# A change to a kernel

A Trainium2 kernel in raw Bass. Each change is traced through the code before it is run; then its result is given, and at the end why.

## The inputs

From the reference program:

~~~python
kernel_name = 'mk_adaln_ffn_d1_seqx_r2_6d2b80'
~~~

The reference program's inputs, by name, type and shape:

~~~text
x: float32 [4, 1024, 1024]
cond_2048: float32 [4, 1024]
L0_cond_W_ih: float32 [1024, 3072]
L0_cond_W_hh: float32 [1024, 3072]
L0_cond_b_ih: float32 [3072]
L0_cond_b_hh: float32 [3072]
L0_ffn_ln_gamma: float32 [1024]
L0_ffn_ln_beta: float32 [1024]
L0_ffn_spline_bases: float32 [64, 16, 16]
L0_ffn_spline_slopes: float32 [64, 16, 16]
L0_ffn_output_scale: float32 [64]
~~~

## The kernel

This version passes the check below. Parts that the changes do not touch are left out, as marked.

~~~python
import math
import concourse.bass as bass
from concourse import mybir
from contextlib import ExitStack
F32 = mybir.dt.float32
F16 = mybir.dt.float16
BF16 = mybir.dt.bfloat16
I32 = mybir.dt.int32
ALU = mybir.AluOpType
ACT = mybir.ActivationFunctionType
AX = mybir.AxisListType
BATCH, SEQ, D = 4, 1024, 1024
P = 128
KB = D // P
CHUNKS = 16
LEN = SEQ // CHUNKS
TOKENS = BATCH * SEQ
SETS = 2
COLS = CHUNKS // SETS * BATCH
QUARTERS = P // COLS
QF = D // QUARTERS
JB = QF // COLS
QW = 3 * QF
RZ = 2 * QF
RECORD = QW + QF
POS = SETS * COLS
WARM_HEADS = 24
WARM_FULL = 20
WARM = WARM_HEADS + WARM_FULL
TILES = LEN // 2
W_SCALE, S_SCALE = 1024.0, 256.0
UNSCALE = 1.0 / (W_SCALE * S_SCALE)
SUM_SCALE = 16.0
TOLERANCE = 2.0 ** -20
DIFF_BOUND = 2.0 ** -8
DIFF_FROM = LEN - WARM_FULL
DIFF_TILE = DIFF_FROM // 2
EARLY = DIFF_TILE - 4
ENDS_TILES = ((0, EARLY), (EARLY, TILES - 2), (TILES - 2, TILES))
ENDS_STEPS = 15
ENDS_MOST = max(b - a for a, b in ENDS_TILES)
NT = 64
SLICE = D // NT
GRID = 16
# ... lines 45 to 50 stand in the diff
BW = TOKENS // NBLK
TB = BW // P
CW = 512
CBLOCKS = 3 * D // CW
KX = 2
XPARTS = KB // KX
PIECES = CBLOCKS * XPARTS
ACCS = CBLOCKS * TB
BANKS = 8
AHEAD = 2 * XPARTS
EARLY_BLOCKS = NBLK - 1
# ... lines 62 to 70 left out
def input_product(nc, ctx, t, W_ih, W_hh, b_ih, b_hh, xT, gi_dram, slopes, gamma, beta, gamma_t, beta_t,
                  out_scale, sign_dram, x_rows, hs_dram, late_w):
    def sb(name, shape, dt=F32):
        return ctx.enter_context(nc.sbuf_tensor(name, shape, dt))
    def sem(name):
        return ctx.enter_context(nc.semaphore(name))
# ... lines 77 to 82 left out
    bias_row = t["bias_row"]
# ... lines 84 to 87 left out
    acc = [ctx.enter_context(nc.psum_tensor(f"acc{i}", [P, CW], F32)) for i in range(BANKS)]
    sign_b = t["late_ring"][:].rearrange("p r a f -> p (r a f)").bitcast(F32)[:, 0:D]
    STAGES = 4
    stages = [wstage[:, 0], wstage[:, 1], xstage[:, 4:4 + KX], xstage[:, 6:6 + KX]]
    w_loaded = [sem(f"w_loaded{i}") for i in range(STAGES)]
    def stage_of(j):
        if j < PIECES:
            return j % 2, j // 2 + 1
        turn, at = divmod(j - PIECES, STAGES)
# ... lines 97 to 111 left out
    with nc.Block() as block:
        @block.sync
        def _(sp):
            def load_w(j, src, m):
                at, times = stage_of(j)
# ... lines 117 to 124 left out
            def load_x(n, k):
                at = 0 if isinstance(n, int) and n == EARLY_BLOCKS else n * BW + BW
# ... lines 127 to 194 left out
        def split_w_hi(act, j, m):
            at, times = stage_of(j)
# ... lines 197 to 305 left out
        def _(pe):
            def products(u, e, ks):
                cb, tb = divmod(e, TB)
                for k in ks:
# ... lines 310 to 313 left out
                    last = nc.tensor.matmul(acc[e % BANKS][:], hi, wl, start=False, stop=k == KB - 1)
# ... lines 315 to 320 left out
            for kp in range(XPARTS):
                pe.wait_ge(w_lo_ready, kp + 1)
                pe.wait_ge(x_lo_ready, kp + 1)
                for e in range(TB):
                    last = products(0, e, range(kp * KX, (kp + 1) * KX))
# ... lines 326 to 340 left out
TILE_UNIT, CLUSTER_UNIT = 64, 272
ROW_SCALE, ROW_ID, ROW_EXT, ROW = 2 * SLICE, 2 * SLICE + 1, 2 * SLICE + 2, 2 * SLICE + 4
def split_exactly(engine, eng, parts, left, src, step):
    step(engine.tensor_copy(parts[0], src))
    step(engine.tensor_tensor(left[0], src, parts[0], ALU.subtract))
# ... lines 346 to 352 stand in the diff
        return ctx.enter_context(nc.semaphore(name))
    def set_sems(name):
        return [sem(f"{name}_{'ab'[s]}") for s in range(SETS)]
    def slot_sems(name):
        return [[sem(f"{name}_{'ab'[s]}{u}") for u in range(2)] for s in range(SETS)]
    w_hi, w_lo, h, hi, flag = t["w_hi"], t["w_lo"], t["h"], t["hi"], t["flag"]
    x_late, bias_row, late_ring = t["x_keep"], t["bias_row"], t["late_ring"]
    late_out = sb("late_out", [P, TB, CW])
    rows_room = x_late[:].rearrange("p a k n -> p (a k n)").bitcast(F32)
    h_tok, xhat, signed = (rows_room[:, i * D:(i + 1) * D] for i in range(3))
# ... lines 363 to 367 left out
    at = ENDS_MOST * (NT + SLICE)
    batch_ends = out_room[:, at:at + 2 * NT].rearrange("p (e t) -> p e t", e=2)
    scores, tkeys, keys, hit_ids = (out_room[:, at + i * NT:at + (i + 1) * NT] for i in range(2, 6))
    hit = out_room[:, at + 6 * NT:at + 6 * NT + NT // 2].bitcast(F16)
    tok_ends = out_room[:, at + 7 * NT:at + 7 * NT + 2 * ENDS_MOST].rearrange("p (e i) -> p e i", e=2)
    pick_now = out_room[:, at + 7 * NT + 2 * ENDS_MOST:at + 7 * NT + 2 * ENDS_MOST + SLICE]
    x_now = out_room[:, at + 8 * NT:at + 8 * NT + SLICE]
    affine_left = xhat[0:NT, D // 2:D // 2 + 4 * SLICE].rearrange("t (a f) -> t a f", a=2)
    bias_room = bias_row[:].rearrange("p q f -> p (q f)")
# ... lines 377 to 382 stand in the diff
    sums = sb("sums", [P, SETS, QW])
    saved_in = [[gi[:, s, u, 0:QW].bitcast(F16).rearrange("p (a f) -> p a f", a=2) for u in range(2)] for s in range(SETS)]
    warm_state = sb("warm_state", [P, SETS, 2, QF])
# ... lines 386 to 391 left out
    z_old = sb("z_old", [P, SETS, QF])
    base = t["base"]
    new_n = n_sum
# ... lines 395 to 414 stand in the diff
    rstd, shift, hits_t = t["rstd"], t["shift"], t["hits_t"]
# ... lines 416 to 422 stand in the diff
    warm_state_loaded, h_stored = (slot_sems(n) for n in ("warm_state_loaded", "h_stored"))
    rz_done, n_done = set_sems("rz_done"), set_sems("n_done")
    rz_sum_ready, hn_ready, rn_ready, n_sum_ready, z_old_ready, new_n_ready, h_ready, turned = (
# ... lines 426 to 432 left out
    curves_loaded, split_step = sem("curves_loaded"), sem("split_step")
    h0_loaded, start_shifted, start_step, gap_step, gap_ready, gap_summed, pass_judged, first_judged = (
        sem(n) for n in ("h0_loaded", "start_shifted", "start_step", "gap_step", "gap_ready", "gap_summed",
                         "pass_judged", "first_judged"))
    y_begun, y_added, h_tok_loaded, sum_ready, mean_ready, square_ready, var_ready, rstd_ready, shift_ready = (
        sem(n) for n in ("y_begun", "y_added", "h_tok_loaded", "sum_ready", "mean_ready", "square_ready", "var_ready",
                         "rstd_ready", "shift_ready"))
    xhat_ready, scaled_ready, signed_ready, signs_ready, hit_ready, tile_id_ready, hit_turned, hit_t_ready, affine_ready = (
        sem(n) for n in ("xhat_ready", "scaled_ready", "signed_ready", "signs_ready", "hit_ready", "tile_id_ready", "hit_turned",
                         "hit_t_ready", "affine_ready"))
    wait_carrier = sem("wait_carrier2")
    late_loaded = t["late_loaded"]
    late_free, late_stored = ([sem(f"{n}{i}") for i in range(TB)] for n in ("late_free", "late_stored"))
# ... lines 446 to 451 stand in the diff
        return p * TILES + i + WARM // 2
    def steps_to(it, u):
# ... lines 454 to 459 stand in the diff
        return 1 - s
    def whole(rows, tile):
        return rows[one(tile)].rearrange("o q p f -> (o q p) f")
    def flat(ap):
        return ap.rearrange("p j f -> p (j f)")
    def passes(eng, body):
        body(0, True)
        eng.wait_ge(pass_judged, 1)
        eng.sem_inc(wait_carrier, 1)
        with eng.If(eng.value_load(flag[0:1, 0:1], min_val=0, max_val=P) > 0):
            with eng.Fori(1, CHUNKS + 1) as p:
                with eng.If(eng.value_load(flag[0:1, 0:1], min_val=0, max_val=P) > 0):
                    body(p, False)
                    eng.wait_ge(pass_judged, p + 1)
                    eng.sem_inc(wait_carrier, 1)
    with nc.Block() as block:
        def pe_products(s, w, state, first, closing):
            for bank, a, b in ((rz_bank[s], 0, RZ), (n_bank[s], RZ, QW)):
                for j in range(JB):
                    for q in range(QUARTERS):
                        last = nc.tensor.matmul(bank[q * COLS:(q + 1) * COLS, 0:b - a], state[:, s, j], w[:, j, q * QW + a:q * QW + b],
# ... lines 481 to 483 left out
        def pe_step(pe, it, u, seeds, mode=FULL):
# ... lines 485 to 506 left out
        def pe_run(pe, it, u, seeds, mode=FULL, after=(None, None)):
            for s in pe_step(pe, it, u, seeds, mode):
                if after[s]:
                    after[s]()
        def pe_late(pe, cb, k):
            pe.wait_ge(late_loaded[k % RING], cb * (KB // RING * 16) + (k // RING * 16 + 16))
            wh, wl = late_ring[:, k % RING, 0], late_ring[:, k % RING, 1]
            for tb in range(TB):
# ... lines 515 to 521 left out
                last = nc.tensor.matmul(late_acc[tb], x_hi, wl, start=False, stop=k == KB - 1)
                if k == KB - 1:
                    last.then_inc(late_done, 1)
            if k < KB - 1:
                last.then_inc(late_used, 1)
        def pe_turn(pe, T):
# ... lines 528 to 533 stand in the diff
            pe.sem_inc(wait_carrier, 1)
            for i in range(a, b):
                for part in range(3):
                    last = nc.tensor.matmul(affine[:, i], hits_t[:, i], t["affine_parts"][:, part], start=part == 0, stop=part == 2)
            last.then_inc(affine_ready, 1)
        @block.tensor
        def _(pe):
            pe.sem_inc(hit_turned, 1)
            def heads(cb):
                for i in range(LATE_STEPS):
                    pe_run(pe, cb * 2 + i // 2, i % 2, 1, HEADS,
                           after=tuple((lambda k=i * SETS + s: pe_late(pe, cb, k)) for s in range(SETS)))
# ... lines 546 to 550 left out
            def one_pass(p, first):
                seeds = p + 2
# ... lines 553 to 558 left out
                def tile(i, ends=None):
                    pe_run(pe, pair_of(p, i), 0, seeds, after=(ends, None))
                    pe_run(pe, pair_of(p, i), 1, seeds, after=(None, lambda: pe_turn(pe, p * TILES + i - 1)))
                with pe.Fori(2, DIFF_TILE - 2 if first else TILES) as i:
                    tile(i)
                if first:
# ... lines 565 to 581 stand in the diff
            pe_spline(pe)
        def act_step(act, it, u, s, turns, mode=FULL, after_gates=None, after_tanh=None):
            n = steps_to(it, u)
            if mode == DIFFS:
                act.wait_ge(rz_done[s], n)
                nc.scalar.activation(rz[:, s], rz_bank[s], ACT.Sigmoid, scale=UNSCALE).then_inc(rz_ready[s], 1)
                nc.scalar.activation(not_z[:, s], rz_bank[s][:, QF:RZ], ACT.Sigmoid, scale=-UNSCALE).then_inc(not_z_ready[s], 1)
            else:
                act.wait_ge(rz_sum_ready[s], n)
                nc.scalar.activation(rz[:, s], sums[:, s, 0:RZ], ACT.Sigmoid).then_inc(rz_ready[s], 1)
                nc.scalar.activation(not_z[:, s], sums[:, s, QF:RZ], ACT.Sigmoid, scale=-1.0).then_inc(not_z_ready[s], 1)
            if after_gates:
                after_gates()
            act.wait_ge(n_sum_ready[s], n)
            nc.scalar.activation(n_act[:, s], n_sum[:, s], ACT.Tanh).then_inc(n_ready[s], 1)
            if after_tanh:
                after_tanh()
            if mode not in (DIFFS, LAST):
                act.wait_ge(turned[s], n + turns)
                nc.scalar.activation(hi[:, s], h_turned[:, s], ACT.Copy, scale=S_SCALE).then_inc(hi_ready[s], 1)
# ... lines 602 to 613 left out
        def act_sum(act, T):
            act.wait_ge(h_tok_loaded, T * 16)
            nc.scalar.activation(xhat[:], h_tok[:], ACT.Copy, accum_out=row_sum[:]).then_inc(sum_ready, 1)
        def act_squares(act, T):
            act.wait_ge(sum_ready, T)
            nc.scalar.activation(neg_mean[:], row_sum[:], ACT.Copy, scale=-1.0 / D).then_inc(mean_ready, 1)
            act.wait_ge(mean_ready, T)
            nc.scalar.activation(xhat[:], h_tok[:], ACT.Square, bias=neg_mean[:], accum_out=square_sum[:]).then_inc(square_ready, 1)
        def act_normalise(act, T, tile):
            act.wait_ge(shift_ready, T)
            nc.scalar.activation(xhat[:], h_tok[:], ACT.Identity, bias=shift[:, one(tile)], scale=rstd[:, one(tile)])\
              .then_inc(xhat_ready, 1)
# ... lines 626 to 631 stand in the diff
                                 scale=SUM_SCALE / (W_SCALE * S_SCALE))\
              .then_inc(hit_t_ready, 1)
        @block.scalar
# ... lines 635 to 640 stand in the diff
                        act_step(act, cb * 2 + i // 2, i % 2, s, 0, HEADS)
            for tb in range(TB):
                act.wait_ge(late_free[tb], CBLOCKS + 1)
            for s in range(SETS):
# ... lines 645 to 650 left out
            def one_pass(p, first):
                turns = p + 1
                if first:
                    act.wait_ge(rows_split, 5)
                for s in range(SETS):
# ... lines 656 to 659 left out
                    act.wait_ge(turned[s], steps_to(pair_of(p, -1), 1) + turns)
                    nc.scalar.activation(hi[:, s], h_turned[:, s], ACT.Copy, scale=S_SCALE).then_inc(hi_ready[s], 1)
# ... lines 662 to 664 left out
                def tile(i, modes, routed):
                    it, T = pair_of(p, i), p * TILES + i
                    def gates(u, s, then=None):
                        def after():
                            if modes[u * s] in (DIFFS, LAST):
                                act_diff(act, it - 1 if (u, s) == (0, 0) else it, u if s else 1 - u, 1 - s)
# ... lines 671 to 678 stand in the diff
                tile(1, (FULL, FULL), False)
                with act.Fori(2, DIFF_TILE - 1 if first else TILES) as i:
                    tile(i, (FULL, FULL), True)
                if first:
                    tile(DIFF_TILE - 1, (FULL, LAST), True)
                    with act.Fori(DIFF_TILE, TILES) as i:
# ... lines 685 to 696 stand in the diff
            dve.wait_ge(late_done, cb * TB + (tb + 1))
            dve.sem_inc(wait_carrier, 1)
            dve.wait_ge(late_stored[tb], cb * 16 + 16)
            dve.sem_inc(wait_carrier, 1)
            nc.vector.scalar_tensor_tensor(out=late_out[:, tb], in0=late_acc[tb], scalar=UNSCALE, in1=bias_room[:, bass.ds(cb * CW, CW)],
                                           op0=ALU.mult, op1=ALU.add).then_inc(late_free[tb], 1)
        def dve_step(dve, it, u, s, seeds, mode=FULL, after_sums=None, after_old=None):
            n = steps_to(it, u)
            h_old, h_new = h[:, s, 1 - u], h[:, s, u]
            if mode == DIFFS:
                dve.wait_ge(n_done[s], n)
                dve.wait_ge(rz_ready[s], n)
                nc.vector.scalar_tensor_tensor(out=rn[:, s], in0=n_bank[s][:, 0:QF], scalar=UNSCALE, in1=rz[:, s, 0:QF],
                                               op0=ALU.mult, op1=ALU.mult).then_inc(rn_ready[s], 1)
# ... lines 711 to 760 left out
            if mode == KEPT:
                dve.wait_ge(saved_hi_ready[s], it * 2 + (u + 1 - WARM_HEADS))
                nc.vector.scalar_tensor_tensor(out=saved[:, s, 1], in0=sums[:, s], scalar=SUM_SCALE, in1=saved[:, s, 0],
                                               op0=ALU.mult, op1=ALU.subtract).then_inc(saved_lo_ready[s], 1)
        def dve_low(dve, s, n):
            dve.wait_ge(hi_ready[s], n)
            nc.vector.scalar_tensor_tensor(out=lo[:, s], in0=h_turned[:, s], scalar=S_SCALE, in1=hi[:, s],
                                           op0=ALU.mult, op1=ALU.subtract).then_inc(lo_ready[s], 1)
        def dve_signed(dve, T):
            dve.wait_ge(xhat_ready, T)
# ... lines 771 to 777 stand in the diff
                dve.wait_ge(route_step, T * ROUTE_STEPS + (done[0] - ROUTE_STEPS))
# ... lines 779 to 788 stand in the diff
                out=by_cluster(keys), in0=csums[:].rearrange("p (c o) -> p c o", o=1).broadcast_to([P, CLUSTERS, PER_CLUSTER]),
                scalar=float(CLUSTER_UNIT), in1=by_cluster(tkeys), op0=ALU.mult, op1=ALU.add), done)
            assert step(nc.vector.tensor_reduce(best[:], keys[:], AX.X, ALU.max), done) == ROUTE_STEPS
            dve.wait_ge(hit_kept, T)
            dve.wait_ge(hit_turned, T)
            nc.vector.tensor_scalar(hit, keys[:], best[:], None, ALU.is_equal).then_inc(hit_ready, 1)
            nc.vector.scalar_tensor_tensor(out=hit_ids[:], in0=keys[:], scalar=best[:], in1=t["tile_ids"][:],
                                           op0=ALU.is_equal, op1=ALU.mult, accum_out=tile_id[:]).then_inc(tile_id_ready, 1)
        def dve_ends(dve, p, batch, part):
            a, b = ENDS_TILES[batch]
            n = b - a
            done = p * (len(ENDS_TILES) * ENDS_STEPS) + batch * ENDS_STEPS
            def step(k, ins):
                ins.then_inc(ends_step, 1)
                dve.wait_ge(ends_step, done + k)
# ... lines 804 to 836 left out
        def _(dve):
# ... lines 838 to 862 left out
            def begin(p, first):
                last = steps_to(pair_of(p, -1), 1)
# ... lines 865 to 880 left out
                for s in moved:
                    dve.wait_ge(turned[s], last + (p + 1))
                    dve_low(dve, s, last + (p + 2))
            def one_pass(p, first):
                seeds = p + 2
                begin(p, first)
                for u in range(2):
                    for s in range(SETS):
                        dve_step(dve, pair_of(p, 0), u, s, seeds)
                def tile(i, modes, routed, ends=None):
                    it, T = pair_of(p, i), p * TILES + i
                    dve_step(dve, it, 0, 0, seeds, modes[0])
# ... lines 893 to 905 stand in the diff
                if first:
                    tile(DIFF_TILE - 2, (FULL, FULL), True, 0)
                    tile(DIFF_TILE - 1, (FULL, LAST), True, 2)
                    with dve.Fori(DIFF_TILE, TILES) as i:
                        tile(i, (DIFFS, DIFFS), True)
                    for s in range(SETS):
                        dve.sem_inc(lo_ready[s], WARM_FULL + 1)
# ... lines 913 to 924 stand in the diff
                dve_ends(dve, p, 1, 0)
                dve.wait_ge(start_step, p + 2)
                dve.wait_ge(start_shifted, p * 64 + 128)
                nc.vector.tensor_tensor(gap_all[:], next_start[:], h_start[:], ALU.subtract).then_inc(gap_step, 1)
                dve.wait_ge(gap_step, p * 2 + 1)
                nc.vector.tensor_reduce(gap[:], gap_all[:], AX.XY, ALU.max, apply_absolute_value=True).then_inc(gap_step, 1)
                dve.wait_ge(gap_step, p * 2 + 2)
                if first:
                    for s in range(SETS):
                        dve.wait_ge(diff_seen[s], WARM_FULL + 1)
                    nc.vector.tensor_scalar(gap_beyond[:], gap[:], TOLERANCE, None, ALU.is_gt).then_inc(first_judged, 1)
                    nc.vector.tensor_tensor(diff_both[:], diff_norm2[:, 0], diff_norm2[:, 1], ALU.add).then_inc(first_judged, 1)
                    dve.wait_ge(first_judged, 2)
                    nc.vector.tensor_reduce(diff_worst[:], diff_both[:], AX.X, ALU.max).then_inc(first_judged, 1)
                    dve.wait_ge(first_judged, 3)
                    nc.vector.scalar_tensor_tensor(out=gap_over[:], in0=diff_worst[:], scalar=(DIFF_BOUND * S_SCALE) ** 2,
                                                   in1=gap_beyond[:], op0=ALU.is_gt, op1=ALU.max).then_inc(gap_ready, 1)
# ... lines 942 to 951 stand in the diff
                    dve_ends(dve, p, 2, part)
            passes(dve, one_pass)
            dve_spline(dve)
        def pool_scale(pool, T, tile):
            pool.wait_ge(square_ready, T)
            pool.sem_inc(wait_carrier, 1)
            nc.gpsimd.tensor_scalar(var_eps[:], square_sum[:], 1.0 / D, LN_EPS, ALU.mult, ALU.add).then_inc(var_ready, 1)
            pool.wait_ge(var_ready, T)
            nc.gpsimd.tensor_tensor(rstd[:, one(tile)], var_eps[:], t["neg_half"][:], ALU.pow).then_inc(rstd_ready, 1)
            pool.wait_ge(rstd_ready, T)
            nc.gpsimd.tensor_tensor(shift[:, one(tile)], neg_mean[:], rstd[:, one(tile)], ALU.mult).then_inc(shift_ready, 1)
        def pool_add(pool, T, tile):
            pool.wait_ge(h_tok_loaded, T * 16)
            pool.wait_ge(y_begun, T * 16)
            pool.sem_inc(wait_carrier, 1)
            pool.dma_start(whole(y_rows, tile), whole(hs_dram, tile), accum_op=ALU.add, max_dma_last_dim=4096)\
              .then_inc(y_added, 16)
        def pool_keep(pool, T, tile):
            pool.wait_ge(tile_id_ready, T)
            nc.gpsimd.tensor_tensor(row_f[:], tile_id[:], t["token_row"][:, one(tile)], ALU.add).then_inc(row_known, 1)
            pool.wait_ge(row_known, T * 2 - 1)
            pool.sem_inc(wait_carrier, 1)
            nc.gpsimd.tensor_copy(row_now[:], row_f[:]).then_inc(row_known, 1)
            nc.gpsimd.tensor_copy(t["row_i"][:, one(tile)], row_f[:])
            nc.gpsimd.tensor_copy(hits[:, one(tile)].rearrange("p o t -> p (o t)"), hit).then_inc(hit_kept, 1)
            pool.wait_ge(row_known, T * 2)
            pool.wait_ge(pick_kept, T)
            pool.sem_inc(wait_carrier, 1)
            for now, rows in ((pick_now, hs_dram), (x_now, x_rows)):
                pool.indirect_dma_start(out=now[:], out_offset=None,
                                        in_=rows.rearrange("i q p (k j) -> (i q p k) j", j=SLICE),
                                        in_offset=bass.IndirectOffsetOnAxis(ap=row_now[:, 0:1], axis=0)).then_inc(picked, 16)
        def pool_pick(pool, T, tile):
            pool.wait_ge(picked, T * 32)
            pool.sem_inc(wait_carrier, 1)
            nc.gpsimd.tensor_tensor(base[:, one(tile)].rearrange("p o j -> p (o j)"), x_now[:], pick_now[:], ALU.add)
            nc.gpsimd.tensor_copy(t["picks"][:, one(tile)].rearrange("p o j -> p (o j)"), pick_now[:]).then_inc(pick_kept, 1)
        @block.gpsimd
        def _(pool):
            pool.sem_inc(hit_kept, 1)
            pool.sem_inc(pick_kept, 1)
            done = [0]
            def step(ins):
# ... lines 995 to 1001 stand in the diff
                split[0] += 1
                ins.then_inc(rows_split, 1)
# ... lines 1004 to 1009 stand in the diff
                    pool_add(pool, T, i - 1)
                    if kept:
                        pool_keep(pool, T - 1, i - 2)
                    pool_scale(pool, T, i - 1)
# ... lines 1014 to 1021 stand in the diff
                pool_add(pool, T, TILES - 1)
                pool_pick(pool, T - 1, TILES - 2)
                pool_keep(pool, p * TILES + TILES, TILES - 1)
                pool_pick(pool, p * TILES + TILES, TILES - 1)
# ... lines 1026 to 1031 left out
        def gi_used(sp, it, s, u, kept=False):
# ... lines 1033 to 1056 left out
        def store_h(sp, it, tile, s, u):
            sp.wait_ge(h_ready[s], steps_to(it, u))
            sp.sem_inc(wait_carrier, 1)
            at = (u * SETS + main_set(s)) * COLS
# ... lines 1061 to 1082 left out
        def _(sp):
# ... lines 1084 to 1088 left out
            def heads(cb, last):
                for i in range(LATE_STEPS):
                    for s in range(SETS):
# ... lines 1092 to 1094 left out
                        if k < KB - RING or not last:
                            if k < KB - 1:
                                sp.wait_ge(late_used, cb * (KB - 1) + (k + 1))
# ... lines 1098 to 1101 left out
                for tb in range(TB):
                    sp.wait_ge(late_free[tb], cb + 2)
                    sp.sem_inc(wait_carrier, 1)
                    sp.dma_start(gi_dram[tb * P:(tb + 1) * P, bass.ds(cb * CW, CW)], late_out[:, tb]).then_inc(late_stored[tb], 16)
            with sp.Fori(0, CBLOCKS - 1) as cb:
# ... lines 1107 to 1112 stand in the diff
                store_state(sp, WARM_HEADS // 2 - 1, s, 1)
            with sp.Fori(WARM_HEADS // 2, WARM // 2 - 1) as it:
                for u in range(2):
                    for s in range(SETS):
# ... lines 1117 to 1120 left out
            def one_pass(p, first):
# ... lines 1122 to 1158 left out
                def rows(i, load):
                    def after(s, u):
# ... lines 1161 to 1177 left out
def spline(nc, ctx, t, y_slices):
    room = t["w_lo"][:].rearrange("p k n -> p (k n)")
    taken = [0]
    def sb(name, shape, dt=F32):
        halves = math.prod(shape[1:]) * (1 if dt == BF16 else 2)
        flat = room[0:shape[0], taken[0]:taken[0] + halves].bitcast(dt)
        taken[0] += (halves + 15) // 16 * 16
        dims = "abc"[:len(shape) - 1]
        return flat.rearrange(f"p ({' '.join(dims)}) -> p {' '.join(dims)}", **dict(zip(dims, shape[1:])))
    def sem(name):
        return ctx.enter_context(nc.semaphore(name))
# ... lines 1189 to 1210 left out
    GROUPS, at = [], 0
    while at < TILES:
        GROUPS.append((at, min(at + (3 if len(GROUPS) % 2 else 4), TILES)))
        at = GROUPS[-1][1]
# ... lines 1215 to 1218 left out
    ends_turned, row_step, rows_split, tok_ready, tok_known, curve_ready, curve_used = (
        sem(n) for n in ("ends_turned", "row_step", "rows_split2", "tok_ready", "tok_known", "curve_ready", "curve_used"))
    math_step, delta_ready, added, ends_ready = (sem(n) for n in ("math_step", "delta_ready", "added", "ends_ready"))
    def curves_of(g):
        a, b = GROUPS[g]
        first = 4 * (g % 2)
        return curve_bank[:, first:first + b - a].rearrange("p i (j c g) -> p (i j) c g", c=2, g=GRID)
    def pe_spline(pe):
# ... lines 1227 to 1252 left out
    def dve_spline(dve):
        done = [0]
        def step(ins):
            done[0] += 1
            ins.then_inc(math_step, 1)
            dve.wait_ge(math_step, done[0])
# ... lines 1259 to 1266 left out
        def cells(n):
            a, b = CELLS[n]
            s = slice(a, b)
            scale, tile_id, low, high = (per_tok[:, s, f] for f in range(4))
# ... lines 1271 to 1290 left out
        def choose(g):
# ... lines 1292 to 1299 left out
            base, slope = (curve[:, :, c, 0].rearrange("p (i j) -> p i j", j=SLICE) for c in range(2))
# ... lines 1301 to 1304 left out
            nc.vector.tensor_tensor(delta[:, s], t["base"][:, s], delta[:, s], ALU.add).then_inc(delta_ready, 1)
# ... lines 1306 to 1310 left out
    def pool_spline(pool):
# ... lines 1312 to 1318 left out
def constants(nc, t):
    made = t["const_made"]
    with nc.Block() as block:
        @block.gpsimd
        def _(pool):
            nc.gpsimd.memset(t["ident"][:], 0.0).then_inc(made, 1)
            pool.wait_ge(made, 1)
            nc.gpsimd.affine_select(out=t["ident"][:], in_=t["ident"][:], compare_op=ALU.not_equal, fill=1.0, base=0,
                                    pattern=[[-1, P]], channel_multiplier=1)
            nc.gpsimd.memset(t["ident_sum"][:], 0.0).then_inc(made, 1)
            pool.wait_ge(made, 2)
# ... lines 1330 to 1335 stand in the diff
            nc.gpsimd.iota(t["tile_ids"][:], pattern=[[P * QSLICES, QUARTERS], [1, QSLICES]], base=0, channel_multiplier=0,
                           allow_small_or_imprecise_dtypes=True)
            nc.gpsimd.iota(t["token_row"][:], pattern=[[P * NT, TILES]], base=0, channel_multiplier=QSLICES,
# ... lines 1339 to 1341 left out
def program(nc, xT, x_rows, h0, W_ih, W_hh, b_ih, b_hh, gamma, beta, gamma_t, beta_t, slopes, tables, out_scale, y):
    gi_dram = nc.dram_tensor("gi_scratch", [TOKENS, 3 * D], F32, kind="Internal").ap()
    sums_dram = nc.dram_tensor("sums_scratch", [WARM_FULL, SETS, P, RECORD], F32, kind="Internal").ap()
    states_dram = nc.dram_tensor("states_scratch", [WARM_FULL + 1, SETS, P, QF], F32, kind="Internal").ap()
    hs_dram = nc.dram_tensor("hs_scratch", [TILES, QUARTERS, P, QF], F32, kind="Internal").ap()
    late_w = nc.dram_tensor("late_w_scratch", [KB, P, CBLOCKS, 2, CW], F16, kind="Internal").ap()
    sign_dram = nc.dram_tensor("sign_scratch", [NT, SLICE], F32, kind="Internal").ap()
    with ExitStack() as ctx:
        shapes = {
            "w_hi": ([P, KB, 3 * D], F16), "w_lo": ([P, KB, 3 * D], F16),
            "h": ([P, SETS, 2, QF], F32), "hi": ([P, SETS, JB, COLS], F16),
            "flag": ([1, 1], I32), "bias_hn": ([P, QF], F32),
            "gamma_s": ([P, D], F32), "beta_s": ([P, D], F32),
            "ident": ([P, P], F32), "ident_sum": ([P, P], F16), "ones": ([P, P], F32), "neg_half": ([P, 1], F32),
# ... lines 1356 to 1362 stand in the diff
        t["gi_loaded"] = [[ctx.enter_context(nc.semaphore(f"gi_loaded_{'ab'[s]}{u}")) for u in range(2)] for s in range(SETS)]
        t["late_loaded"] = [ctx.enter_context(nc.semaphore(f"late_loaded{i}")) for i in range(RING)]
        t["const_made"] = ctx.enter_context(nc.semaphore("const_made"))
# ... lines 1366 to 1370 left out
        t["base"] = ctx.enter_context(nc.sbuf_tensor("base", [P, TILES, SLICE], F32))
        t["banks"] = ctx.enter_context(nc.psum_tensor("banks", [P, BANKS, 512], F32))
# ... lines 1373 to 1375 left out
        t["affine_parts"] = ctx.enter_context(nc.sbuf_tensor("affine_parts", [NT, 3, 2 * SLICE], BF16))
        t["records"] = t["picks"]
        t["ends"] = ctx.enter_context(nc.sbuf_tensor("ends", [P, 2, NT], F32))
        t["hits_t"] = t["late_ring"][0:NT].rearrange("t r a f -> t (r a f)").bitcast(BF16).rearrange("t (i p) -> t i p", p=P)
# ... lines 1380 to 1386 stand in the diff
    import concourse.bacc as bacc
    from concourse.bass_utils import run_bass_kernel_spmd
    def lay(a):
# ... lines 1390 to 1418 left out
~~~

## The check

Each version is built for the chip and then run in the instruction-level simulator with its race detector on. The run must end, and the outputs must be finite and agree with the reference within bounds. A version can fail by a data race, a semaphore race, a deadlock, NaN or inf, wrong values, a read of memory that it has not written, or a refusal by the build. The simulator fills memory that was never written with NaN and refuses most reads of bytes that still belong to an earlier tile.

## Change 1, to the kernel above

~~~diff
--- before.py
+++ after.py
@@ -45,6 +45,7 @@
 PER_CLUSTER = 8
 CLUSTERS = NT // PER_CLUSTER
 QSLICES = QF // SLICE
+BLOCK_SLICES = P // SLICE
 LN_EPS = 1e-5
 BIG = 1e30
 NBLK = 8
@@ -346,7 +347,8 @@
     step(engine.tensor_copy(parts[1], left[0]))
     step(engine.tensor_tensor(left[1], left[0], parts[1], ALU.subtract))
     return engine.tensor_copy(parts[2], left[1])
-def recurrence(nc, ctx, t, h0, gi_dram, sums_dram, states_dram, hs_dram, x_rows, y_rows, tables, late_w, pe_spline, dve_spline, pool_spline):
+def recurrence(nc, ctx, t, h0, gi_dram, sums_dram, states_dram, hs_dram, x_rows, y_rows, tables, late_w, gamma, beta, sign_dram,
+               pe_spline, dve_spline, pool_spline):
     def sb(name, shape, dt=F32):
         return ctx.enter_context(nc.sbuf_tensor(name, shape, dt))
     def sem(name):
@@ -377,6 +379,9 @@
     saved = bias_room[:, 0:SETS * QW].bitcast(F16).rearrange("p (s a f) -> p s a f", s=SETS, a=2)
     hits = bias_room[:, SETS * QW:SETS * QW + TILES * NT // 2].bitcast(BF16).rearrange("p (i t) -> p i t", t=NT)
     signs = bias_room[:, SETS * QW + TILES * NT // 2:SETS * QW + TILES * NT // 2 + D // 2].bitcast(BF16)
+    feature_cols = sb("feature_cols", [P, 3, KB])
+    score_w = t["score_w"]
+    signs_t = signs.rearrange("p (k n) -> p k n", n=P)
     lo = sb("lo", [P, SETS, JB, COLS], F16)
     h_turned = sb("h_turned", [P, SETS, JB, COLS])
     gi = t["gi"]
@@ -395,20 +400,12 @@
     old_less = sums[:, :, 0:QF]
     diff = [sums[:, s, RZ:RZ + QF // 2].bitcast(F16) for s in range(SETS)]
     gap_all = rn
-    gap = sb("gap", [P, 1])
-    gap_over = sb("gap_over", [P, 1])
-    gap_beyond = sb("gap_beyond", [P, 1])
+    column = sb("column", [P, 11])
+    (gap, gap_over, gap_beyond, diff_worst, row_sum, neg_mean, square_sum, var_eps, best, tile_id, row_f) = (
+        column[:, i:i + 1] for i in range(11))
     diff_norm2 = sb("diff_norm2", [P, SETS, WARM_FULL + 1])
     diff_both = sb("diff_both", [P, WARM_FULL + 1])
-    diff_worst = sb("diff_worst", [P, 1])
-    row_sum = sb("row_sum", [P, 1])
-    neg_mean = sb("neg_mean", [P, 1])
-    square_sum = sb("square_sum", [P, 1])
-    var_eps = sb("var_eps", [P, 1])
     csums = sb("csums", [P, CLUSTERS])
-    best = sb("best", [P, 1])
-    tile_id = sb("tile_id", [P, 1])
-    row_f = sb("row_f", [P, 1])
     row_now = sb("row_now", [P, 1], I32)
     ends_hit = bias_room[:, 0:ENDS_MOST * NT].rearrange("p (i t) -> p i t", t=NT)
     curves, *curves_left = (a[0:NT, 0:2 * SLICE * GRID] for a in (xhat, signed, h_tok))
@@ -416,7 +413,10 @@
     banks = t["banks"]
     rz_bank = [banks[:, s] for s in range(SETS)]
     n_bank = [banks[:, SETS + s] for s in range(SETS)]
-    hit_bank, misc_bank = banks[:, 4], banks[:, 5]
+    hit_bank = banks[:, 4]
+    score_bank, gap_bank = hit_bank[:, 2 * P:2 * P + NT], hit_bank[:, 3 * P:3 * P + 1]
+    row_bank = [banks[:, 5 + g] for g in range(2)]
+    assert EARLY * 2 * SLICE >= 512
     affine = banks[:, 6:8].rearrange("p b f -> p (b f)").rearrange("p (i f) -> p i f", f=2 * SLICE)
     late_acc = [banks[:, 4 + tb] for tb in range(TB)]
     gi_loaded = t["gi_loaded"]
@@ -446,6 +446,10 @@
     late_used, late_done = sem("late_used"), sem("late_done")
     row_known, hit_kept, picked, pick_kept = (sem(n) for n in ("row_known", "hit_kept", "picked", "pick_kept"))
     route_step, rows_split, ends_step = sem("route_step"), sem("rows_split"), sem("ends_step")
+    scores_ready = sem("scores_ready")
+    rows_turned, half_signs = ([sem(f"{n}{g}") for g in range(2)] for n in ("rows_turned", "half_signs"))
+    TURN_FROM = DIFF_TILE - 1
+    TURNED = TILES - TURN_FROM + 1
     ROUTE_STEPS = 5
     FULL, HEADS, KEPT, DIFFS, LAST = range(5)
     def pair_of(p, i):
@@ -454,6 +458,8 @@
         return it * 2 + (u + 1)
     def from_diffs(it):
         return it * 2 - pair_of(0, DIFF_TILE) * 2
+    def nth(T):
+        return T + (1 - TURN_FROM)
     def one(i):
         return slice(i, i + 1) if isinstance(i, int) else bass.ds(i, 1)
     def main_set(s):
@@ -528,6 +534,23 @@
             pe.wait_ge(hit_ready, T)
             pe.sem_inc(wait_carrier, 1)
             nc.tensor.matmul(hit_bank[0:NT, 0:P], hit, t["ident_sum"][:], start=True, stop=True).then_inc(hit_turned, 1)
+        def pe_rows(pe, T, g):
+            if g == 0:
+                pe.wait_ge(xhat_ready, T)
+                pe.sem_inc(wait_carrier, 1)
+            pe.wait_ge(half_signs[g], nth(T))
+            pe.sem_inc(wait_carrier, 1)
+            for k in range(KB // 2):
+                last = nc.tensor.transpose(row_bank[g][:, k * P:(k + 1) * P], xhat[:, (g * (KB // 2) + k) * P:(g * (KB // 2) + k + 1) * P],
+                                           t["ident"][:])
+            last.then_inc(rows_turned[g], 1)
+        def pe_scores(pe, T):
+            pe.wait_ge(half_signs[1], nth(T) + 1)
+            pe.sem_inc(wait_carrier, 1)
+            for k in range(KB):
+                last = nc.tensor.matmul(score_bank[:, k * BLOCK_SLICES:(k + 1) * BLOCK_SLICES], signs_t[:, k], score_w[:, k],
+                                        start=True, stop=True)
+            last.then_inc(scores_ready, 1)
         def pe_affine(pe, p, batch):
             a, b = ENDS_TILES[batch]
             pe.wait_ge(hit_t_ready, p * TILES + b)
@@ -565,17 +588,29 @@
                     pe.wait_ge(rows_split, 5)
                     tile(DIFF_TILE - 2, lambda: pe_affine(pe, 0, 0))
                     tile(DIFF_TILE - 1)
+                    pe.wait_ge(rows_split, 6)
+                    pe.sem_inc(wait_carrier, 1)
+                    pe.wait_ge(ends_step, 4)
+                    pe.sem_inc(wait_carrier, 1)
                     with pe.Fori(DIFF_TILE, TILES) as i:
-                        pe_run(pe, pair_of(0, i), 0, seeds, DIFFS)
-                        pe_run(pe, pair_of(0, i), 1, seeds, DIFFS, after=(None, lambda: pe_turn(pe, i - 1)))
+                        pe_run(pe, pair_of(0, i), 0, seeds, DIFFS, after=(lambda: pe_rows(pe, i - 1, 0), lambda: pe_rows(pe, i - 1, 1)))
+                        pe_run(pe, pair_of(0, i), 1, seeds, DIFFS, after=(lambda: pe_scores(pe, i - 1), lambda: pe_turn(pe, i - 1)))
                 else:
                     pe_affine(pe, p, 0)
                 T = p * TILES + TILES
+                def scores(T):
+                    for g in range(2):
+                        pe_rows(pe, T, g)
+                    pe_scores(pe, T)
+                if first:
+                    scores(T - 1)
                 pe_affine(pe, p, 1)
                 pe_turn(pe, T - 1)
                 pe.wait_ge(gap_ready, p + 1)
-                nc.tensor.matmul(misc_bank[:, 64:65], t["ones"][:], gap_over[:], start=True, stop=True)\
+                nc.tensor.matmul(gap_bank, t["ones"][:], gap_over[:], start=True, stop=True)\
                   .then_inc(gap_summed, 1)
+                if first:
+                    scores(T)
                 pe_turn(pe, T)
                 pe_affine(pe, p, 2)
             passes(pe, one_pass)
@@ -626,6 +661,17 @@
         def act_signs(act, T):
             act.wait_ge(signed_ready, T)
             nc.scalar.activation(signs[:], signed[:], ACT.Sign).then_inc(signs_ready, 1)
+        def act_half_signs(act, T, g):
+            if g == 0:
+                act.wait_ge(tile_id_ready, T - 1)
+                act.sem_inc(wait_carrier, 1)
+            act.wait_ge(rows_turned[g], nth(T))
+            act.sem_inc(wait_carrier, 1)
+            for k in range(KB // 2):
+                at = g * (KB // 2) + k
+                last = nc.scalar.activation(signs_t[:, at], row_bank[g][:, k * P:(k + 1) * P], ACT.Sign,
+                                            bias=feature_cols[:, 1, at:at + 1], scale=feature_cols[:, 0, at:at + 1])
+            last.then_inc(half_signs[g], 1)
         def act_hit(act, T, tile):
             act.wait_ge(hit_turned, T + 1)
             nc.scalar.activation(hits_t[:, one(tile)].rearrange("t o p -> t (o p)"), hit_bank[0:NT, 0:P], ACT.Copy,
@@ -635,6 +681,8 @@
         def _(act):
             for s in range(SETS):
                 act.sem_inc(hi_ready[s], 1)
+            for g in range(2):
+                act.sem_inc(half_signs[g], 1)
             with act.Fori(0, CBLOCKS) as cb:
                 for i in range(LATE_STEPS):
                     for s in range(SETS):
@@ -671,8 +719,17 @@
                             if then:
                                 then()
                         return after
-                    act_step(act, it, 0, 0, turns, modes[0], gates(0, 0), (lambda: act_signs(act, T - 1)) if routed else None)
-                    act_step(act, it, 0, 1, turns, modes[0], gates(0, 1), lambda: act_sum(act, T))
+                    def signs_of_last():
+                        if modes[0] == DIFFS:
+                            act_half_signs(act, T - 1, 0)
+                        elif routed:
+                            act_signs(act, T - 1)
+                    def rows_of_last():
+                        if modes[0] == DIFFS:
+                            act_half_signs(act, T - 1, 1)
+                        act_sum(act, T)
+                    act_step(act, it, 0, 0, turns, modes[0], gates(0, 0), signs_of_last)
+                    act_step(act, it, 0, 1, turns, modes[0], gates(0, 1), rows_of_last)
                     act_step(act, it, 1, 0, turns, modes[1], gates(1, 0), lambda: act_squares(act, T))
                     act_step(act, it, 1, 1, turns, modes[1], gates(1, 1, (lambda: act_hit(act, T - 1, i - 2)) if routed else None),
                              lambda: act_normalise(act, T, i - 1))
@@ -685,12 +742,18 @@
                         tile(i, (DIFFS, DIFFS), True)
                     act_diff(act, pair_of(p, TILES - 1), 1, 1)
                 T = p * TILES + TILES
-                act_signs(act, T - 1)
+                def signs_of(T):
+                    if first:
+                        for g in range(2):
+                            act_half_signs(act, T, g)
+                    else:
+                        act_signs(act, T)
+                signs_of(T - 1)
                 act_sum(act, T)
                 act_squares(act, T)
                 act_normalise(act, T, TILES - 1)
                 act_hit(act, T - 1, TILES - 2)
-                act_signs(act, T)
+                signs_of(T)
                 act_hit(act, T, TILES - 1)
             passes(act, one_pass)
         def dve_late(dve, cb, tb):
@@ -771,7 +834,7 @@
             nc.vector.tensor_tensor(signed[:], xhat[:], t["gamma_s"][:], ALU.mult).then_inc(scaled_ready, 1)
             dve.wait_ge(scaled_ready, T)
             nc.vector.tensor_tensor(signed[:], signed[:], t["beta_s"][:], ALU.add).then_inc(signed_ready, 1)
-        def dve_route(dve, T):
+        def dve_route(dve, T, by_product=False):
             def step(ins, done):
                 done[0] += 1
                 ins.then_inc(route_step, 1)
@@ -779,10 +842,16 @@
                 return done[0]
             def by_cluster(ap):
                 return ap[:].rearrange("p (c t) -> p c t", t=PER_CLUSTER)
-            dve.wait_ge(signs_ready, T)
             done = [0]
-            step(nc.vector.tensor_reduce(scores[:], signs[:].rearrange("p (t j) -> p t j", j=SLICE), AX.X, ALU.add), done)
-            step(nc.vector.scalar_tensor_tensor(out=tkeys[:], in0=scores[:], scalar=float(TILE_UNIT), in1=t["tile_ramp"][:],
+            if by_product:
+                dve.wait_ge(scores_ready, nth(T))
+                done[0] += 1
+                dve.sem_inc(route_step, 1)
+            else:
+                dve.wait_ge(signs_ready, T)
+                step(nc.vector.tensor_reduce(scores[:], signs[:].rearrange("p (t j) -> p t j", j=SLICE), AX.X, ALU.add), done)
+            step(nc.vector.scalar_tensor_tensor(out=tkeys[:], in0=score_bank if by_product else scores[:], scalar=float(TILE_UNIT),
+                                                in1=t["tile_ramp"][:],
                                                 op0=ALU.mult, op1=ALU.add), done)
             step(nc.vector.tensor_reduce(csums[:], by_cluster(tkeys), AX.X, ALU.add), done)
             step(nc.vector.scalar_tensor_tensor(
@@ -893,13 +962,16 @@
                     if ends is not None:
                         dve_ends(dve, 0, 0, ends)
                     dve_step(dve, it, 0, 1, seeds, modes[0])
-                    if routed:
+                    if routed and modes[0] != DIFFS:
                         dve_route(dve, T - 1)
                     dve_step(dve, it, 1, 0, seeds, modes[1])
                     if ends is not None:
                         dve_ends(dve, 0, 0, ends + 1)
+                    if modes[0] == DIFFS:
+                        dve_route(dve, T - 1, True)
                     dve_step(dve, it, 1, 1, seeds, modes[1])
-                    dve_signed(dve, T)
+                    if modes[1] == FULL:
+                        dve_signed(dve, T)
                 tile(1, (FULL, FULL), False)
                 with dve.Fori(2, DIFF_TILE - 2 if first else TILES) as i:
                     tile(i, (FULL, FULL), True)
@@ -913,12 +985,14 @@
                         dve.sem_inc(turned[s], WARM_FULL + 1)
                         dve.sem_inc(rz_sum_ready[s], WARM_FULL)
                         dve.sem_inc(hn_ready[s], WARM_FULL)
+                    for skipped in (scaled_ready, signed_ready, signs_ready):
+                        dve.sem_inc(skipped, TURNED)
                 T = p * TILES + TILES
                 last = steps_to(pair_of(p, TILES - 1), 1)
                 for s in range(SETS):
                     dve.wait_ge(h_ready[s], last)
                 nc.vector.tensor_copy(next_start[:, 0], h[:, 1, 1]).then_inc(start_step, 1)
-                dve_route(dve, T - 1)
+                dve_route(dve, T - 1, first)
                 if not first:
                     for part in range(4):
                         dve_ends(dve, p, 0, part)
@@ -942,10 +1016,11 @@
                 else:
                     nc.vector.tensor_scalar(gap_over[:], gap[:], TOLERANCE, None, ALU.is_gt).then_inc(gap_ready, 1)
                 dve.wait_ge(gap_summed, p + 1)
-                nc.vector.tensor_copy(flag[:], misc_bank[0:1, 64:65]).then_inc(pass_judged, 1)
+                nc.vector.tensor_copy(flag[:], gap_bank[0:1]).then_inc(pass_judged, 1)
                 dve_ends(dve, p, 1, 1)
-                dve_signed(dve, T)
-                dve_route(dve, T)
+                if not first:
+                    dve_signed(dve, T)
+                dve_route(dve, T, first)
                 dve_ends(dve, p, 1, 2)
                 dve_ends(dve, p, 1, 3)
                 for part in range(4):
@@ -995,7 +1070,7 @@
                 done[0] += 1
                 ins.then_inc(split_step, 1)
                 pool.wait_ge(split_step, done[0])
-            pool.wait_ge(curves_loaded, 16)
+            pool.wait_ge(curves_loaded, 4 * 16)
             step(split_exactly(nc.gpsimd, pool, [t["curve_parts"][:, i] for i in range(3)], curves_left, curves, step))
             split = [0]
             def row_step(ins):
@@ -1004,6 +1079,9 @@
                 pool.wait_ge(rows_split, split[0])
             row_step(split_exactly(nc.gpsimd, pool, [t["affine_parts"][:, i] for i in range(3)], [affine_left[:, i] for i in range(2)],
                                    t["rows"][:, 0:2 * SLICE], row_step))
+            row_step(nc.gpsimd.tensor_tensor(score_w[:], score_w[:],
+                                             feature_cols[:, 2].rearrange("p (k o) -> p k o", o=1).broadcast_to([P, KB, BLOCK_SLICES]),
+                                             ALU.mult))
             def one_pass(p, first):
                 def tile(i, kept):
                     T = p * TILES + i
@@ -1014,8 +1092,14 @@
                     if kept:
                         pool_pick(pool, T - 1, i - 2)
                 tile(1, False)
-                with pool.Fori(2, TILES) as i:
+                with pool.Fori(2, DIFF_TILE if first else TILES) as i:
                     tile(i, True)
+                if first:
+                    with pool.Fori(DIFF_TILE, TILES) as i:
+                        pool_add(pool, i, i - 1)
+                        pool_scale(pool, i, i - 1)
+                        pool_keep(pool, i - 1, i - 2)
+                        pool_pick(pool, i - 1, i - 2)
                 T = p * TILES + TILES
                 pool_keep(pool, T - 1, TILES - 2)
                 pool_scale(pool, T, TILES - 1)
@@ -1107,6 +1191,9 @@
                 heads(cb, False)
             heads(CBLOCKS - 1, True)
             sp.dma_start(curves, tables[:]).then_inc(curves_loaded, 16)
+            for f, src in enumerate((gamma.rearrange("o (k p) -> p (o k)", p=P), beta.rearrange("o (k p) -> p (o k)", p=P),
+                                     sign_dram.rearrange("t j -> (t j)").rearrange("(k p) -> p k", p=P))):
+                sp.dma_start(feature_cols[:, f], src, allow_slow_non_contiguous=True).then_inc(curves_loaded, 16)
             for q in range(QUARTERS):
                 sp.dma_start(next_start[q * COLS:q * COLS + BATCH, 1], h0[q]).then_inc(h0_loaded, 16)
             for s in range(SETS):
@@ -1330,6 +1417,13 @@
             nc.gpsimd.affine_select(out=t["ident_sum"][:], in_=t["ident_sum"][:], compare_op=ALU.not_equal,
                                     fill=W_SCALE * S_SCALE / SUM_SCALE, base=0, pattern=[[-1, P]], channel_multiplier=1)
             nc.gpsimd.memset(t["ones"][:], 1.0)
+            nc.gpsimd.memset(t["score_w"][:], 1.0).then_inc(made, 1)
+            pool.wait_ge(made, 3)
+            nc.gpsimd.affine_select(out=t["score_w"][:], in_=t["score_w"][:], compare_op=ALU.is_ge, fill=0.0, base=0,
+                                    pattern=[[0, KB], [-SLICE, BLOCK_SLICES]], channel_multiplier=1).then_inc(made, 1)
+            pool.wait_ge(made, 4)
+            nc.gpsimd.affine_select(out=t["score_w"][:], in_=t["score_w"][:], compare_op=ALU.is_ge, fill=0.0, base=SLICE - 1,
+                                    pattern=[[0, KB], [SLICE, BLOCK_SLICES]], channel_multiplier=-1)
             nc.gpsimd.memset(t["neg_half"][:], -0.5)
             nc.gpsimd.iota(t["tile_ramp"][:], pattern=[[-1, CLUSTERS], [-PER_CLUSTER, PER_CLUSTER]], base=TILE_UNIT - 1, channel_multiplier=0,
                            allow_small_or_imprecise_dtypes=True)
@@ -1356,7 +1450,7 @@
             "tile_ramp": ([P, NT], F32), "tile_ids": ([P, NT], F32),
             "token_row": ([P, TILES], F32), "rows": ([NT, ROW], F32),
             "stage": ([P, 2 * SETS * RECORD], F32), "late_ring": ([P, RING, 2, CW], F16),
-            "x_keep": ([P, 2, KB, BW], F16), "bias_row": ([P, QUARTERS, QW], F32),
+            "score_w": ([P, KB, BLOCK_SLICES], BF16), "x_keep": ([P, 2, KB, BW], F16), "bias_row": ([P, QUARTERS, QW], F32),
         }
         t = {n: ctx.enter_context(nc.sbuf_tensor(n, s, d)) for n, (s, d) in shapes.items()}
         t["gi"] = t["stage"][:].rearrange("p (u s f) -> p s u f", u=2, s=SETS)
@@ -1380,7 +1474,7 @@
         t["curve_parts"] = ctx.enter_context(nc.sbuf_tensor("curve_parts", [NT, 3, 2 * SLICE * GRID], BF16))
         with ExitStack() as phase:
             recurrence(nc, phase, t, h0, gi_dram, sums_dram, states_dram, hs_dram, x_rows,
-                       y, tables, late_w, *spline(nc, phase, t, y.rearrange("i q p (k j) -> (i q p k) j", j=SLICE)))
+                       y, tables, late_w, gamma, beta, sign_dram, *spline(nc, phase, t, y.rearrange("i q p (k j) -> (i q p k) j", j=SLICE)))
 def kernel(x, cond_2048, L0_cond_W_ih, L0_cond_W_hh, L0_cond_b_ih, L0_cond_b_hh, L0_ffn_ln_gamma, L0_ffn_ln_beta,
            L0_ffn_spline_bases, L0_ffn_spline_slopes, L0_ffn_output_scale):
     import numpy as np
~~~

### Trace

1. Hunks in order.
 - `BLOCK_SLICES` = 128/16 = 8; new `recurrence` arguments.
 - New `feature_cols` [P,3,8] F32; `signs_t` views `signs` as [P,8,128]; eleven [P,1] tensors become slices of `column`.
 - PSUM: `score_bank` is bank 4 columns 256:320, `gap_bank` bank 4 column 384, `row_bank` banks 5 and 6; `misc_bank` goes.
 - New semaphores `scores_ready`, `rows_turned`, `half_signs`; `TURN_FROM` = 21, `TURNED` = 12, `nth(T)` = T-20.
 - PE: `pe_rows`, `pe_scores`, their placement in the DIFFS loop and tail, and the gap product in bank 4.
 - ACT: `act_half_signs`, its initial increments and calls.
 - DVE: `dve_route(by_product)`, skipped `dve_signed`, catch-up increments, the flag read from `gap_bank`.
 - Pool: `curves_loaded` 64, a sixth `rows_split` step on `score_w`, a reordered loop.
 - SP: three column loads. Constants: `score_w`.

2. Constants. The two selects leave `score_w[p,k,b]` = 1 where 0 <= p-16b <= 15. The memset is waited at `made` 3 and the first select at 4. The last select has no increment; its next printed user is in the later recurrence. Space: 96 + 128 bytes are added and eleven small tensors become one, so growth is small.

3. Loads. SP puts curves plus three column loads on `curves_loaded`, and pool waits for `4 * 16`, the whole total. Does ACT read `feature_cols` without a wait? Pool's sixth `row_step` follows that wait, PE waits `rows_split, 6`, and ACT waits `rows_turned`. The chain carries the loads to ACT. The split count is 4 inner steps, one returned, one new: 6.

4. Arithmetic. The transpose puts feature k*128+p on partition p; ACT computes Sign(gamma*x+beta). The product contracts features against ±1 weights, so column k*8+b is slice t. BF16 holds these values exactly. `sign_dram` as (t j) matches f = 16t+j. `gamma_s` and `beta_s` appear to carry the sign already, so moving it into the weights preserves the score, though their filling is not shown.

5. Counts. First DIFFS trip i=22: T=21, nth=1, met by ACT's initial `sem_inc`. Middle i=26: T=25, nth=5. Last i=31: T=30, nth=10. The tail gives 11 and 12. `pe_scores` waits nth+1, meaning the half for this T. `dve_signed` last runs in tile 20, since tile 21 has LAST. Thus `signed_ready` is 20, plus 12 = 32, and pass 1 asks 33 for its first. `signs_ready`: DVE itself has waited for 20 before adding 12, so no wait is met early.

6. Buffer reuse. Is `xhat` overwritten under PE? `rows_of_last` waits `rows_turned[1]` before `act_sum`. Is `signs_t` overwritten under `pe_scores(T-1)`? ACT waits `tile_id_ready, T - 1`, which follows DVE's `scores_ready` wait. At T=21 it waits 20, after DVE's reduce of the old `signs`. The row banks are refilled only after `half_signs[g]` reaches nth(T). All three hold.

7. Bank 6 also holds affine batch 0. 18*32 = 576 columns, so batches 1 and 2 start in bank 7. PE waits `ends_step, 4` before the first transpose into bank 6. The steps that read `affine` are in lines left out, so whether 4 suffices cannot be read here.

8. Deadlock in the loop. PE rows need the `xhat_ready` of the previous tile; ACT's halves need those rows; PE scores need the halves; DVE's route comes after `dve_step(it, 1, 0)` and needs the scores; `pe_turn` needs `hit_ready`; ACT's hit needs the turn. No arrow goes back. Pool's scale before keep frees normalisation earlier. In the tail PE does scores(31), turn(31), gap, scores(32), turn(32); ACT does halves 31, normalise 32, hit 31, halves 32. This completes too.

9. Route steps: `dve.sem_inc(route_step, 1)` replaces the reduce, keeping five. The next operation takes one PSUM input, `score_bank`, and `tile_ramp` in SBUF; that is legal.

10. Bank 4 inside the loop: three users share it. `pe_scores(i-1)` comes after ACT's half, which comes after `act_hit(i-2)` in ACT's FIFO. DVE's read ends before `hit_ready`, which `pe_turn` awaits. `act_hit(i-1)` reads after the turn, and the next scores follow another half. Each pair is ordered.

11. Bank 4 in the tail. PE issues `pe_turn(pe, T - 1)` with T=32, waits `gap_ready`, then writes `gap_bank` over all 128 partitions. ACT's `act_hit(act, T - 1, TILES - 2)` reads `hit_bank[0:NT, 0:P]`, the same bank, after `hit_turned` 32. Is there a wait between them? `gap_ready` follows DVE's route(31), the ends part, `start_shifted`, the gap operations and `diff_seen`. The printed DVE lines carry no wait for `hit_t_ready` 32; `pe_affine(p,1)` asks only `p * TILES + b` = 30. On ACT, hit 31 sits behind normalise 32, which awaits pool's `shift_ready`. So PE's write and ACT's read are unordered in quadrants 0 and 1 of bank 4. Before the change the gap product went to bank 5.

12. The same tail has a second case. DVE's `tensor_copy(flag[:], gap_bank[0:1])` waits only `gap_summed`, while ACT's hit 31 reads bank 4, and PE's scores(32), gated by `half_signs[1]`, writes it. PE never waits for `pass_judged` there. The columns are disjoint, but the Trainium skill's PSUM page says different engines on one bank and quadrant collide even at disjoint columns, reads against reads included, and must be guarded by bank.

13. Weighing. Addressing, counts, values and deadlock come out clean; the `ends_step` threshold is unreadable. The standing fault is the gap product and flag read moved into the bank that ACT's hit 31 reads, with no ordering wait in the printed lines. It is schedule-dependent in time but unordered on every schedule. A detector looking only at bytes would let it through, which leaves real doubt. The forecast is a PSUM bank conflict in the tail of the first pass.

Verdict before the run: it fails with a data race (chance of passing: 42 in 100).

### Result

The version failed with a data race.

~~~text
PsumBankConflict: PSUM bank conflict (core 0): PE WRITE(banks) and the earlier Activation READ(banks) both use PSUM bank 4, partitions 0-31, and nothing orders them: the earlier instruction is Activation instruction #1463 and engine PE is only synchronized with Activation instructions through #1458.
Prior Instruction I-12490 : ACT Activation wait:S[hit_turned]>=32 out=[dt.bfloat16@late_ring_set+3840:[[4096, 64], [1, 128]]] in=[dt.float32@banks_set+2048:[[4096, 64], [1, 128]], 0, 0.00006103515625, 0] func=ActivationFunctionType.Copy  update:S[hit_t_ready]++1
Current Instruction I-9992 :  PE Matmult wait:S[gap_ready]>=1 out=[dt.float32@banks_set+2432:[[4096, 128], [1, 1]]] in=[dt.float32@column_set+1:[[11, 128], [1, 1]], dt.float32@ones_set:[[128, 128], [1, 128]]] start_tensor_calc=True stop_tensor_calc=True tile_size=(128, 128) tile_position=(0, 0)  update:S[gap_summed]++1
~~~

## Trying a fix

Step 11 found this: Activation I-12490, waiting `hit_turned` 32, reads bank 4 unordered against I-9992, the `gap_bank` product. A repair must make PE await `hit_t_ready` 31. Step 12's remaining slip needs `pass_judged` before `scores(T)`, separating the flag copy from PE's next bank 4 writes.

~~~diff
--- before.py
+++ after.py
@@ -607,8 +607,12 @@
                 pe_affine(pe, p, 1)
                 pe_turn(pe, T - 1)
+                pe.wait_ge(hit_t_ready, T - 1)
+                pe.sem_inc(wait_carrier, 1)
                 pe.wait_ge(gap_ready, p + 1)
                 nc.tensor.matmul(gap_bank, t["ones"][:], gap_over[:], start=True, stop=True)\
                   .then_inc(gap_summed, 1)
                 if first:
+                    pe.wait_ge(pass_judged, p + 1)
+                    pe.sem_inc(wait_carrier, 1)
                     scores(T)
                 pe_turn(pe, T)
~~~

`hit_t_ready` 31 puts hit 31 before both the gap product and, through `gap_summed`, the flag read. `pass_judged` puts that read before `scores(T)`. Neither wait closes a cycle: ACT's hit 31 already ran before the product, and DVE copies the flag before route 32. In later passes `hit_ready` orders the copy before `pe_turn`. A fault in the hidden spline or second-pass lines is the main risk, so passing is likely but not certain. Chance of passing: 82 in 100.

The patched version passed the check.

The run confirms that the two waits together satisfy the check; the patched version was not run on a chip. The patch cures the fault, and the `pass_judged` hunk was not tested alone. The gap product can no longer run before ACT's normalise 32 and hit 31 have finished. "A repair must make PE await `hit_t_ready` 31" is too strong: `gap_bank` could sit in bank 5, whose half 31 read PE has already awaited, with the `pass_judged` wait kept.

## Why change 1 failed

The rule that decides the case, in the message and on the Trainium skill's PSUM page, goes by bank and quadrant, not by address. Before the change `misc_bank`, bank 5, protected the gap product and the flag read: ACT's hit reads stayed in bank 4.

A chip is exposed too: the PSUM page measures `PSUM_COLLISION`, status 1004 and wrong reads when such accesses overlap. Whether these two overlap in time was not run.

The trace in hindsight. Step 11 decided it. Its one slip is the count in "no wait for `hit_t_ready` 32": unlike `hit_turned`, that semaphore shows no initial increment, and `pe_affine` asks for one count per tile, so hit 31 raises it to 31. The missing wait is the same. The result settles step 13's doubt about a detector that looks only at bytes, since the message names a shared bank and partitions 0-31 although the columns are disjoint.

Step 12's hazard, the flag read against ACT's hit 31 and against `scores(32)` in bank 4, was not reported by the failing run, which stopped at the gap product. In the patched version the wait for hit 31 stands before the gap product, and so before the flag read, and `pass_judged` holds back `scores(T)`. Steps 4 and 7 left points to unprinted lines, and step 11 speaks only of the printed DVE lines.

To carry over. When a PSUM result is moved into a bank that already has users, list every engine's reads and writes of that whole bank around the new position. For each pair from two engines that share a quadrant, find the wait or chain of waits that orders it, disjoint columns included.
